# A change to a kernel

A Trainium2 kernel in raw Bass. Each change is traced through the code before it is run; then its result is given, and at the end why.

## The inputs

The reference program's inputs, by name, type and shape:

~~~text
L0_attn_x: float32 [4, 512, 128]
L0_attn_W_in: float32 [128, 128]
L0_attn_b_in: float32 [128]
L0_attn_log_A: float32 [128]
L0_attn_B_vec: float32 [128]
L0_attn_C: float32 [128, 128]
L0_attn_D: float32 [128]
L0_ffn_w_gate: float32 [352, 128]
L0_ffn_w_up: float32 [352, 128]
L0_ffn_w_down: float32 [128, 352]
L1_attn_Wq: float32 [128, 1024]
L1_attn_Wk: float32 [128, 1024]
L1_attn_Wv: float32 [128, 1024]
L1_attn_pre_proj: float32 [16, 16]
L1_attn_post_proj: float32 [16, 16]
L1_attn_mem_k: float32 [16, 16, 64]
L1_attn_mem_v: float32 [16, 16, 64]
L1_attn_Wo: float32 [1024, 128]
L1_attn_bo: float32 [128]
L1_ffn_w12: float32 [8, 256, 128]
L1_ffn_w3: float32 [8, 128, 128]
L1_ffn_shared_w1: float32 [512, 128]
L1_ffn_shared_w2: float32 [512, 128]
L1_ffn_shared_w3: float32 [128, 512]
L1_ffn_router_w: float32 [8, 128]
L1_ffn_expert_bias: float32 [8]
~~~

## The kernel

This version passes the check below. Parts that the changes do not touch are left out, as marked.

~~~python
import concourse.bass as bass
from concourse import mybir
from contextlib import ExitStack
F32 = mybir.dt.float32
I32 = mybir.dt.int32
BF16 = mybir.dt.bfloat16
ALU = mybir.AluOpType
ACT = mybir.ActivationFunctionType
AX = mybir.AxisListType
P = 128
B, T, D = 4, 512, 128
TT = T // P
FI, QB = 352, 16
FCH = [(0, 128), (128, 128), (256, 96)]
H, DH, MEM, TOPK = 16, 64, 16, 64
C = H * DH // P
NE, RH, SH = 8, 128, 4
UNITS = NE + SH
W = MEM + T
NT = [MEM + P * (t + 1) for t in range(TT)]
OFF = [sum(NT[:t]) for t in range(TT)]
STOT = sum(NT)
HEADS = B * H
TURNS = [[(t, 0) for t in range(TT)], [(t, 1) for t in range(1, TT)], [(2, 2), (3, 2), (3, 3)]]
DOWN = 2.0 ** -64
HIDDEN = -2.0 ** -4
LOW = -3e38
REST = 0x7FFFFFFF
WIN = 8
AIM = TOPK - 0.5
GAIN = 0.7
BELOW = -16.0
SAMPLE = (48, 128)
EPS = 1e-5
def mix_jobs():
    return iter(range(10))
def unit(i):
    return divmod(i, UNITS)
def mixed_layers_kernel(nc, xT, W_in, b_in, log_A, B_vec, Cm, Dv, w_gate, w_up, w_down, WqT, WkT, WvT,
                        pre, post, memkT, memvT, Wo, bo, w12T, w3T, s1T, s2T, s3T, rwT, ebias, steer, outT):
    ctx = ExitStack()
    with ctx:
        def sb(name, shape, dt=F32):
            return ctx.enter_context(nc.sbuf_tensor(name, shape, dt))
        def pb(name, cols):
            return ctx.enter_context(nc.psum_tensor(name, [P, cols], F32))
        names = {}
        def sem(name):
            if name not in names:
                names[name] = ctx.enter_context(nc.semaphore(name))
            return names[name]
        ident = sb("ident", [P, P])
# ... lines 53 to 56 left out
        earlier = sb("earlier", [P, NE, NE])
# ... lines 58 to 77 left out
        AT = sb("AT", [P, H, D])
        G = sb("G", [P, H, MEM])
# ... lines 80 to 96 left out
        turned = sb("turned", [P, 7, T])
        hqT = turned[:, 0:6, :].rearrange("p (a k) n -> p a k n", a=2)
        diag = turned[:, 0:B, :]
        Y = [sb(f"Y{i}", [P, W]) for i in range(2)]
        U_st = [turned[:, 3 + i, :].rearrange("p (t d) -> p t d", t=TT) for i in range(2)]
        PT = [turned[:, i, 0:P * len(TURNS[i])] for i in range(3)]
        mem_w = sb("mem_w", [P, TT, H, MEM])
        memT = turned[:, 5:7, :]
        Sx = [sb(f"Sx{i}", [P, TT, W]) for i in range(2)]
        Ex = [sb(f"Ex{i}", [P, TT, W]) for i in range(2)]
# ... lines 107 to 110 left out
        def tiles_of(flat):
            return [flat[:, OFF[t]:OFF[t] + NT[t]] for t in range(TT)]
# ... lines 113 to 116 left out
        cf = [sb(f"cf{i}", [P, 5, TT]) for i in range(2)]
        moved = sb("moved", [P, TT])
        nthr = [[sb(f"nthr{i}_{k}", [P, TT]) for k in range(2)] for i in range(2)]
        signs = [sb(f"signs{i}", [P, TT]) for i in range(2)]
        over = [sb(f"over{i}", [P, TT]) for i in range(2)]
        unread = [sb(f"unread{i}", [P, STOT], BF16) for i in range(2)]
        away = sb("away", [P, TT])
        away2 = sb("away2", [P, TT])
        flips = sb("flips", [P, TT], I32)
# ... lines 126 to 131 left out
        hits = sb("hits", [1, 1 + TT], I32)
# ... lines 133 to 136 left out
        rinv = [sb(f"rinv{i}", [P, TT]) for i in range(2)]
        RT = B * TT
# ... lines 139 to 148 left out
        bA = pb("bA", 512)
        bBC = pb("bBC", 1024)
        bI = pb("bI", 512)
        bE = pb("bE", 512)
# ... lines 153 to 156 left out
        turn_banks = [bF, bG, bI]
        scores_in = [bA[:, 0:NT[0]], bA[:, OFF[1]:OFF[1] + NT[1]], bBC[:, 0:NT[2]], bBC[:, 512 - MEM:1024]]
        hits_in = bA[0:1, 512 - TT * WIN:512]
        octo = quad + [bE[:, :], bF[:, :], bG[:, :], bH[:, :]]
        block = ctx.enter_context(nc.Block())
        mm = nc.tensor.matmul
# ... lines 163 to 178 left out
        LOADED = {k: 16 * len(v) for k, v in loads.items()}
        @block.sync
        def _(sp):
            for b in range(B):
                sp.dma_start(xr[:, b, :], xT[b, :, :]).then_inc(sem(f"x_loaded{b}"), 16)
            for key in ("w_small", "w_qk", "w_fp4", "w_vo", "w_moe"):
                for dst, src in loads[key]:
                    sp.dma_start(dst, src).then_inc(sem(key), 16)
            for b in range(B):
                sp.wait_ge(sem("out_ready"), b + 1)
                sp.dma_start(outT[b, :, :], xc[:, b, :]).then_inc(sem("stored"), 16)
            sp.wait_ge(sem("stored"), 16 * B)
        @block.tensor
        def _(pe):
# ... lines 193 to 211 left out
            def means(q, sequences):
                for b in sequences:
                    if q == 0:
                        pe.wait_ge(sem(f"x_loaded{b}"), 16)
                    elif q < 3:
                        pe.wait_ge(sem("res_ready"), B * (q - 1) + b + 1)
                    else:
                        pe.wait_ge(sem("sum_taken"), b + 1)
                    mm(quad[b], mean_w[:, :], xr[:, b, :], start=True, stop=True).then_inc(sem("ln_mean"), 1)
            def deviations(q):
                for b in range(B):
                    pe.wait_ge(sem("ln_sq"), B * q + b + 1)
                    for t in range(TT):
                        last = mm(quad[b][:, t:t + 1], sq[:, b, t * P:t * P + P], mean_w[:, 0:1], start=True, stop=True)
                    last.then_inc(sem("ln_var"), 1)
                for b in range(B):
                    pe.wait_ge(sem("ln_diag"), B * q + b + 1)
                    mm(quad[b], ones_w[:, :], diag[:, b, :], start=True, stop=True).then_inc(sem("ln_wide"), 1)
# ... lines 230 to 268 left out
            def gate_up(b):
                pe.wait_ge(sem("xqT_copied"), b + 1)
                for t in range(TT):
                    i = TT * b + t
                    if i >= 2:
                        pe.wait_ge(sem("h_tok_done"), i - 1)
                    mm(quad[i % 2][:, 0:FI], sq[:, b, t * P:t * P + P], guT[:, 0, :], start=True, stop=True)
                    mm(quad[2 + i % 2][:, 0:FI], sq[:, b, t * P:t * P + P], guT[:, 1, :], start=True, stop=True).then_inc(sem("gu_done"), 1)
# ... lines 277 to 298 left out
            def keys(g):
                b, h = divmod(g, H)
                if g >= 4:
                    pe.wait_ge(sem("u_copied"), g - 3)
                elif g:
                    pe.wait_ge(sem("y_copied"), g)
                mm(bE[:, :], AT[:, h, :], xn[:, b, :], start=True, stop=True).then_inc(sem("y_done"), 1)
            def projected(g):
                b, h = divmod(g, H)
                pe.wait_ge(sem("y_copied"), min(g + 4, HEADS))
                for jt in range(TT):
                    done = mm(bE[:, jt * P:jt * P + P], xn[:, b, jt * P:jt * P + P], Bw[:, h, :], start=True, stop=True)
                done.then_inc(sem("projected"), 1)
            def scores(g):
                b, h = divmod(g, H)
                k = Y[g % 2]
                pe.wait_ge(sem("g_staged"), g + 1)
                pe.wait_ge(sem("y_copied"), g + 1)
                if g:
                    pe.wait_ge(sem("fetched"), TT * (g - 1) + 2)
                for t in range(TT):
                    x_t = xn[:, b, t * P:t * P + P]
                    if t == 2 and g:
                        pe.wait_ge(sem("fetched"), TT * g)
                    if t < 3:
                        last = mm(scores_in[t], x_t, k[:, 0:NT[t]], start=True, stop=True)
                    else:
                        mm(scores_in[3][:, 0:MEM], x_t, k[:, 0:MEM], start=True, stop=True).then_inc(sem("s_done"), 1)
                        last = mm(scores_in[3][:, MEM:W], x_t, k[:, MEM:W], start=True, stop=True)
                    if t in (1, 3):
                        last.then_inc(sem("s_done"), 1)
            def turn_weights(g):
                for i in (2, 1, 0):
                    pe.wait_ge(sem("normed"), TT * g + (2, 3, 4)[2 - i])
                    for k, (t, jt) in enumerate(TURNS[i]):
                        a = MEM + jt * P
                        last = nc.tensor.transpose(turn_banks[i][:, k * P:k * P + P], Ex[g % 2][:, t, a:a + P], ident[:, :])
                    last.then_inc(sem(f"turned{i}"), 1)
            def values(g):
                b, h = divmod(g, H)
                u = U_st[g % 2]
                pe.wait_ge(sem("u_copied"), g + 1)
                if h == 0 and b:
                    pe.wait_ge(sem("sum_taken"), b)
                for i in (2, 1, 0) if h else (0, 1, 2):
                    pe.wait_ge(sem(f"pt_copied{i}"), g + 1)
                    if i < 2:
                        last = mm(bH[:, i * P:T], u[:, i, :], PT[i], start=h + i == 0, stop=False)
                    else:
                        mm(bH[:, 2 * P:T], u[:, 2, :], PT[2][:, 0:2 * P], start=False, stop=False)
                        last = mm(bH[:, 3 * P:T], u[:, 3, :], PT[2][:, 2 * P:3 * P], start=False, stop=False)
                last.then_inc(sem("pv_done"), 1)
            def found(g):
                pe.wait_ge(sem("pick_ready"), g + 1)
                mm(hits_in, ones_w[:, 0:1], pick[:, :, :], start=True, stop=True).then_inc(sem("hits_ready"), 1)
            def memory_values(b):
                pe.wait_ge(sem("mem_ready"), H * (b + 1))
                for i in range(2):
                    bank = turn_banks[1 + i]
                    for t in range(TT):
                        last = nc.tensor.transpose(bank[:, t * P:t * P + P], mem_w[:, t, 8 * i:8 * i + 8, :], ident[:, :])
                    last.then_inc(sem("memT_done"), 1)
                for i in range(2):
                    pe.wait_ge(sem("memT_copied"), 2 * b + i + 1)
                    last = mm(bH[:, :], Um[:, i, :], memT[:, i, :], start=False, stop=i == 1)
                last.then_inc(sem("att_done"), 1)
            pe.wait_ge(sem("ln_out"), 3 * B)
            for g in range(-4, HEADS + 1):
                if 0 <= g + 2 < HEADS:
                    scores(g + 2)
                if 0 <= g < HEADS:
                    found(g)
                if g == HEADS:
                    pe.wait_ge(sem("fetched"), TT * HEADS)
                    pe.wait_ge(sem("hits_read"), HEADS)
                    means(3, range(B - 1))
                if 0 <= g - 1:
                    turn_weights(g - 1)
                if 0 <= g < HEADS:
                    projected(g)
                if 0 <= g - 1:
                    values(g - 1)
                    if g % H == 0:
                        memory_values(g // H - 1)
                if g + 4 < HEADS:
                    keys(g + 4)
            means(3, (B - 1,))
            deviations(3)
            for b in range(B):
                pe.wait_ge(sem("ln_out"), 3 * B + b + 1)
                for t in range(TT):
                    last = mm(bH[:, (TT * b + t) * NE:(TT * b + t + 1) * NE], xn[:, b, t * P:t * P + P], rw_s[:, :], start=True, stop=True)
            last.then_inc(sem("route_done"), 1)
            def up(i):
                b, u = unit(i)
                if i >= 2:
# ... lines 395 to 403 left out
                mm(quad[i % 2], w1, xn[:, b, :], start=True, stop=True)
                mm(quad[2 + i % 2], w2, xn[:, b, :], start=True, stop=True).then_inc(sem("mo_up"), 1)
                if u == SH - 2:
                    pe.wait_ge(sem("gates_ready"), b + 1)
# ... lines 408 to 423 left out
        def _(act):
            cp = ACT.Copy
            jobs = mix_jobs()
            def mix_copy(k=1):
                for _ in range(k):
                    j = next(jobs)
                    act.wait_ge(sem("mix_done"), j + 1)
                    four = bH[:, :].rearrange("p (h d) -> p h d", h=4)
                    if j < 4:
# ... lines 433 to 440 left out
            def squares(q, sequences):
                for b in sequences:
                    act.wait_ge(sem("ln_xc"), B * q + b + 1)
                    nc.scalar.activation(sq[:, b, :], xc[:, b, :], ACT.Square).then_inc(sem("ln_sq"), 1)
            def diagonals(q):
                for b in range(B):
                    act.wait_ge(sem("ln_inv"), B * q + b + 1)
                    nc.scalar.activation(rstd[:, TT * b:TT * b + TT], rstd[:, TT * b:TT * b + TT], ACT.Sqrt)
                    act.drain()
                    for t in range(TT):
                        last = nc.scalar.activation(diag[:, b, t * P:t * P + P], ident[:, :], cp, scale=rstd[:, TT * b + t:TT * b + t + 1])
                    last.then_inc(sem("ln_diag"), 1)
            act.wait_ge(sem("ident_ready"), 1)
            squares(0, range(B))
            diagonals(0)
            act.wait_ge(sem("w_small"), LOADED["w_small"])
            nc.scalar.activation(negA[:, :], vecs[:, 1:2], ACT.Exp).then_inc(sem("expA"), 1)
            act.wait_ge(sem("bB_ready"), 1)
            for b in range(B):
                act.wait_ge(sem("u_done"), b + 1)
                nc.scalar.activation(sq[:, b, :], quad[b], ACT.Identity, scale=vecs[:, 2:3], bias=bB[:, :]).then_inc(sem("scan_in_ready"), 1)
            mix_copy(3)
            act.wait_ge(sem("w4_turned"), 1)
            for i in range(2):
                nc.scalar.activation(guT[:, i, :], quad[i][:, 0:FI], cp)
# ... lines 466 to 470 left out
            for b in range(B):
                act.wait_ge(sem("xt_done"), b + 1)
                nc.scalar.activation(xc[:, b, :], quad[b], cp).then_inc(sem("x_tok_ready"), 1)
            mix_copy(1)
            for b in range(B):
                act.wait_ge(sem("xqT_done"), b + 1)
                nc.scalar.activation(sq[:, b, :], octo[4 + b % 3], cp).then_inc(sem("xqT_copied"), 1)
                if b < 2:
                    mix_copy(1)
            def silus(b):
                for i in range(TT * b, TT * b + TT):
                    act.wait_ge(sem("gu_done"), i + 1)
                    nc.scalar.activation(hsilu[:, i % 2, :], quad[i % 2][:, 0:FI], ACT.Silu).then_inc(sem("hsilu_ready"), 1)
            silus(0)
            mix_copy(1)
            for b in range(B):
# ... lines 487 to 489 left out
                for k, (o, n) in enumerate(FCH):
                    act.wait_ge(sem("hqT_done"), 3 * b + k + 1)
                    nc.scalar.activation(hqT[0:n, b % 2, k, :], octo[4 + k][0:n, :], cp).then_inc(sem("hqT_copied"), 1)
            squares(2, range(B))
            diagonals(2)
            def key_copy(g):
                act.wait_ge(sem("y_done"), g + 1)
                if g >= 2:
                    act.wait_ge(sem("s_done"), 3 * (g - 1))
                nc.scalar.activation(Y[g % 2][:, MEM:W], bE[:, :], cp).then_inc(sem("y_copied"), 1)
            def tally(g, i):
                if i == 0:
                    act.wait_ge(sem("fetched"), TT * (g + 1))
                act.wait_ge(sem(f"nthr{i}_ready"), g + 1)
                bias = cf[g % 2][:, 0, :] if i == 0 else nthr[g % 2][0][:, :]
                for t in range(TT):
                    last = nc.scalar.activation(unread[0][:, OFF[t]:OFF[t] + NT[t]], Sx[g % 2][:, t, 0:NT[t]], ACT.Sign, bias=bias[:, t:t + 1],
                                                accum_out=signs[i][:, t:t + 1])
                last.then_inc(sem(f"tallied{i}"), 1)
            def count(g):
                act.wait_ge(sem("nthr2_ready"), g + 1)
                for t in range(TT):
                    last = nc.scalar.activation(unread[1][:, OFF[t]:OFF[t] + NT[t]], Sx[g % 2][:, t, 0:NT[t]], ACT.Sign, bias=nthr[g % 2][1][:, t:t + 1],
                                                accum_out=over[g % 2][:, t:t + 1])
                last.then_inc(sem("counted"), 1)
            def weigh(g):
                if g >= 2:
                    act.wait_ge(sem("turned0"), g - 1)
                    act.wait_ge(sem("mem_ready"), g - 1)
                act.wait_ge(sem("nmax_ready"), g + 1)
                for t in range(TT):
                    nc.scalar.activation(Ex[g % 2][:, t, 0:NT[t]], Sx[g % 2][:, t, 0:NT[t]], ACT.Exp,
                                         bias=nmax[g % 2][:, t:t + 1], scale=1 / DOWN).then_inc(sem("exp_done"), 1)
            def turned_copy(g, i):
                act.wait_ge(sem(f"turned{i}"), g + 1)
                if g:
                    act.wait_ge(sem("pv_done"), g)
                nc.scalar.activation(PT[i], turn_banks[i][:, 0:P * len(TURNS[i])], cp).then_inc(sem(f"pt_copied{i}"), 1)
            def memory_copies(b):
                for i in range(2):
                    act.wait_ge(sem("memT_done"), 2 * b + i + 1)
                    nc.scalar.activation(memT[:, i, :], turn_banks[1 + i][:, :], cp).then_inc(sem("memT_copied"), 1)
            for g in range(-3, HEADS + 1):
                if 0 <= g + 1 < HEADS:
                    tally(g + 1, 0)
                if g + 3 < HEADS:
                    key_copy(g + 3)
                if g >= HEADS:
                    squares(3, range(B - 1))
                if 0 <= g - 1:
                    turned_copy(g - 1, 2)
                if 0 <= g + 1 < HEADS:
                    tally(g + 1, 1)
                    weigh(g + 1)
                    count(g + 1)
                if g > 0 and g % H == 0:
                    memory_copies(g // H - 1)
            squares(3, (B - 1,))
            diagonals(3)
            act.wait_ge(sem("route_done"), 1)
            nc.scalar.activation(score[:, :, :], bH[:, 0:RT * NE].rearrange("p (t e) -> p t e", t=RT), ACT.Sigmoid).then_inc(sem("score_ready"), 1)
            for i in range(B * UNITS):
                b, u = unit(i)
                act.wait_ge(sem("mo_up"), i + 1)
                if i >= 2:
                    act.wait_ge(sem("mo_ready"), i - 1)
                nc.scalar.activation(mo_s[:, i % 2, :], quad[i % 2], ACT.Silu).then_inc(sem("mo_silu"), 1)
                if u == SH - 2:
                    act.wait_ge(sem("gT_done"), b + 1)
                    nc.scalar.activation(gT[b % 2][:, :], octo[4][0:3 * NE, :], cp).then_inc(sem("gT_copied"), 1)
        @block.vector
        def _(dve):
            V = nc.vector
# ... lines 563 to 590 left out
            def centre(q, sequences):
                for b in sequences:
                    dve.wait_ge(sem("ln_mean"), B * q + b + 1)
                    V.tensor_tensor(xc[:, b, :], xr[:, b, :], quad[b], ALU.subtract).then_inc(sem("ln_xc"), 1)
            def scale(q):
                for b in range(B):
                    r = rstd[:, TT * b:TT * b + TT]
                    dve.wait_ge(sem("ln_var"), B * q + b + 1)
                    V.tensor_scalar(r, quad[b][:, 0:TT], EPS, None, ALU.add)
                    dve.drain()
                    V.reciprocal(r, r).then_inc(sem("ln_inv"), 1)
                for b in range(B):
                    dve.wait_ge(sem("ln_wide"), B * q + b + 1)
                    V.tensor_tensor(xn[:, b, :], xc[:, b, :], quad[b], ALU.mult).then_inc(sem("ln_out"), 1)
            centre(0, range(B))
            scale(0)
            dve.wait_ge(sem("w_small"), LOADED["w_small"])
            V.tensor_tensor(bB[:, :], vecs[:, 0:1], vecs[:, 2:3], ALU.mult).then_inc(sem("bB_ready"), 1)
            dve.wait_ge(sem("expA"), 1)
            V.tensor_scalar(negA[:, :], negA[:, :], -1.0, None, ALU.mult)
# ... lines 611 to 613 left out
            for b in range(B):
                dve.wait_ge(sem("scan_in_ready"), b + 1)
                V.tensor_tensor_scan(xc[:, b, :], decay[:, :], sq[:, b, :], 0.0, ALU.mult, ALU.add).then_inc(sem("scan_done"), 1)
                V.scalar_tensor_tensor(xr[:, b, :], xn[:, b, :], vecs[:, 3:4], xr[:, b, :], ALU.mult, ALU.add)
            dve.wait_ge(sem("w_fp4"), LOADED["w_fp4"])
# ... lines 619 to 624 left out
            for b in range(B):
                dve.wait_ge(sem("y_ssm"), b + 1)
                V.tensor_tensor(xr[:, b, :], xr[:, b, :], octo[4 + b % 3], ALU.add).then_inc(sem("res_ready"), 1)
            centre(1, range(B))
            scale(1)
# ... lines 630 to 633 left out
            def down_add(b):
                dve.wait_ge(sem("down_done"), b + 1)
                V.tensor_tensor(xr[:, b, :], xr[:, b, :], bE[:, :], ALU.add).then_inc(sem("res_ready"), 1)
            for b in range(B):
                for t in range(TT):
                    i = TT * b + t
                    dve.wait_ge(sem("hsilu_ready"), i + 1)
                    V.tensor_tensor(h_tok[b][:, t, :], hsilu[:, i % 2, :], quad[2 + i % 2][:, 0:FI], ALU.mult).then_inc(sem("h_tok_done"), 1)
                dve.drain()
                quantise(h_tok[b].rearrange("p t f -> p (t f)"), TT * FI).then_inc(sem("hq_ready"), 1)
# ... lines 644 to 649 left out
            dve.wait_ge(sem("w_moe"), LOADED["w_moe"])
            dve.wait_ge(sem("masks_ready"), 1)
            def fetch(g):
                for t in range(TT):
                    if t != 1:
                        dve.wait_ge(sem("s_done"), 3 * g + (1, 0, 2, 3)[t])
                    V.tensor_tensor_reduce(out=Sx[g % 2][:, t, 0:NT[t]], in0=scores_in[t], in1=causal[:, W - NT[t]:W], scale=DOWN, scalar=LOW,
                                           op0=ALU.add, op1=ALU.max, accum_out=rmax[g % 2][:, t:t + 1]).then_inc(sem("fetched"), 1)
            def measure(g):
                x = Sx[g % 2]
                dve.wait_ge(sem("fetched"), TT * g + 1)
                V.tensor_reduce(size[g % 2][:, 0:1], x[:, 0, MEM:MEM + SAMPLE[0]], AX.X, ALU.add, apply_absolute_value=True)
                dve.wait_ge(sem("fetched"), TT * g + 4)
                V.tensor_reduce(size[g % 2][:, 1:TT], x[:, 1:TT, MEM:MEM + SAMPLE[1]], AX.X, ALU.add,
                                apply_absolute_value=True).then_inc(sem("sized"), 1)
            def flip(g):
                dve.wait_ge(sem("counted"), g + 1)
                V.tensor_tensor(away[:, :], over[g % 2][:, :], steer_s[:, 5, :], ALU.add).then_inc(sem("away_ready"), 1)
                dve.wait_ge(sem("away_ready"), g + 1)
                V.tensor_scalar(flips[:, :], away[:, :].bitcast(I32), REST, None, ALU.bitwise_or).then_inc(sem("flips_ready"), 1)
                dve.wait_ge(sem("flips_ready"), g + 1)
                for t in (3, 2, 1, 0):
                    dve.wait_ge(sem("y_ready"), TT * g + 4 - t)
                    V.tensor_scalar(near[t].bitcast(I32), y[g % 2][t].bitcast(I32), flips[:, t:t + 1], None, ALU.bitwise_xor).then_inc(sem("flipped"), 1)
            def nearest(g, tiles):
                for t in tiles:
                    dve.wait_ge(sem("flipped"), TT * g + 4 - t)
                    last = V.max(top[:, t, :], near[t])
                last.then_inc(sem("topped"), 1)
            def read_hits(g):
                dve.wait_ge(sem("hits_ready"), g + 1)
                with nc.allow_low_precision(reason="whole numbers up to 512"):
                    V.tensor_reduce(hits[:, 0:1], hits_in, AX.X, ALU.add).then_inc(sem("hits_read"), 1)
            def turned_copy(g, i):
                dve.wait_ge(sem(f"turned{i}"), g + 1)
                if g:
                    dve.wait_ge(sem("pv_done"), g)
                V.tensor_copy(PT[i], turn_banks[i][:, 0:P * len(TURNS[i])]).then_inc(sem(f"pt_copied{i}"), 1)
            def value_copy(g):
                dve.wait_ge(sem("projected"), g + 1)
                if g >= 2:
                    dve.wait_ge(sem("pv_done"), g - 1)
                V.tensor_copy(U_st[g % 2], bE[:, :].rearrange("p (t d) -> p t d", t=TT)).then_inc(sem("u_copied"), 1)
            def redo_missed(g):
                dve.wait_ge(sem("hits_read"), g + 1)
                with dve.If(dve.value_load(hits[0:1, 0:1]) < TT * P):
                    with nc.allow_low_precision(reason="whole numbers up to 128"):
                        V.tensor_reduce(hits[:, 1:1 + TT], hits_in.rearrange("p (t k) -> p t k", t=TT), AX.X, ALU.add)
                    for t in range(TT):
                        V.tensor_copy(near[t], y[g % 2][t])
                    dve.drain()
                    per_tile = [dve.value_load(hits[0:1, 1 + t:2 + t]) for t in range(TT)]
                    with dve.Fori(0, TOPK // WIN):
                        for t in range(TT):
                            with dve.If(per_tile[t] < P):
                                V.max(top_all[:, :], near[t])
                                dve.drain()
                                V.tensor_copy(yk[:, t:t + 1], top_all[:, WIN - 1:WIN])
                                V.match_replace(near[t], top_all[:, :], near[t], LOW)
                                dve.drain()
            def keep(g):
                for t in range(TT):
                    dve.wait_ge(sem("exp_done"), TT * g + t + 1)
                    V.scalar_tensor_tensor(Ex[g % 2][:, t, 0:NT[t]], y[g % 2][t], yk[:, t:t + 1], Ex[g % 2][:, t, 0:NT[t]],
                                           ALU.is_ge, ALU.mult, accum_out=rsum[:, t:t + 1]).then_inc(sem("kept"), 1)
                dve.wait_ge(sem("kept"), TT * (g + 1))
                V.reciprocal(rinv[g % 2][:, :], rsum[:, :]).then_inc(sem("p_ready"), 1)
            def take_sum(b):
                dve.wait_ge(sem("att_done"), b + 1)
                V.scalar_tensor_tensor(xr[:, b, :], bH[:, :], vecs[:, 4:5], xr[:, b, :], ALU.add, ALU.add).then_inc(sem("sum_taken"), 1)
            def select(g):
                flip(g)
                nearest(g, (3, 2))
                nearest(g, (1, 0))
                read_hits(g)
                dve.wait_ge(sem("topped"), 2 * g + 2)
                V.tensor_tensor(picked_top[:, :, :], pick[:, :, :], top[:, :, :], ALU.mult).then_inc(sem("top_picked"), 1)
                if g:
                    turned_copy(g - 1, 1)
                dve.wait_ge(sem("top_picked"), g + 1)
                V.tensor_reduce(vk[:, :], picked_top[:, :, :], AX.X, ALU.add).then_inc(sem("vk_ready"), 1)
                if g:
                    turned_copy(g - 1, 0)
                dve.wait_ge(sem("vk_ready"), g + 1)
                V.tensor_tensor(yk[:, :].bitcast(I32), vk[:, :].bitcast(I32), flips[:, :], ALU.bitwise_xor).then_inc(sem("yk_ready"), 1)
                redo_missed(g)
                dve.wait_ge(sem("yk_ready"), g + 1)
                keep(g)
            for g in range(-2, HEADS + 1):
                if 0 <= g < HEADS:
                    select(g)
                if g + 2 < HEADS:
                    fetch(g + 2)
                    measure(g + 2)
                if 0 <= g < HEADS:
                    value_copy(g)
                if g > H and g % H == 1:
                    take_sum(g // H - 1)
            turned_copy(HEADS - 1, 1)
            turned_copy(HEADS - 1, 0)
            centre(3, range(B - 1))
            take_sum(B - 1)
            centre(3, (B - 1,))
# ... lines 753 to 780 left out
            def add_out(b):
                dve.wait_ge(sem("mo_down"), UNITS * (b + 1))
                V.tensor_tensor(xc[:, b, :], xr[:, b, :], octo[6 + b % 2], ALU.add).then_inc(sem("out_ready"), 1)
            for i in range(B * UNITS):
                b, u = unit(i)
# ... lines 786 to 804 left out
        def _(pool):
# ... lines 806 to 821 left out
            Gp.tensor_copy(ident_h[:, :], ident[:, :])
            pool.drain().then_inc(sem("masks_ready"), 1)
            for j in mix_jobs():
                if j == 0:
                    for key in ("w_qk", "w_vo"):
                        pool.wait_ge(sem(key), LOADED[key])
                for c in range(C):
                    if j:
                        pool.wait_ge(sem("mix_used"), C * (j - 1) + c + 1)
                    if j < 8:
                        w, m = ((wq_s, pre_s), (wo_s, post_s))[j // 4]
# ... lines 833 to 839 left out
                    last.then_inc(sem("mix_ready"), 1)
            pool.wait_ge(sem("mix_copied"), 10)
            def stage_memory_keys(g):
                if g >= 2:
                    pool.wait_ge(sem("s_done"), 3 * (g - 1))
                Gp.tensor_copy(Y[g % 2][:, 0:MEM], G[:, g % H, :]).then_inc(sem("g_staged"), 1)
            def first_threshold(g):
                ph = g % 2
                pool.wait_ge(sem("sized"), g + 1)
                if g >= 2:
                    pool.wait_ge(sem("counted"), g - 1)
                Gp.tensor_tensor(cf[ph][:, :, :], size[ph][:, :].unsqueeze(1).broadcast_to((P, 5, TT)), steer_s[:, 0:5, :],
                                 ALU.mult).then_inc(sem("nthr0_ready"), 1)
                Gp.tensor_scalar(nmax[ph][:, :], rmax[ph][:, :], -1 / DOWN, None, ALU.mult).then_inc(sem("nmax_ready"), 1)
            def move(g, i):
                ph = g % 2
                pool.wait_ge(sem(f"tallied{i}"), g + 1)
                Gp.tensor_tensor(moved[:, :], signs[i][:, :], cf[ph][:, 2 + i, :], ALU.mult)
                if i == 0:
                    pool.drain()
                    Gp.tensor_tensor(nthr[ph][0][:, :], moved[:, :], cf[ph][:, 1, :], ALU.add).then_inc(sem("nthr1_ready"), 1)
                    pool.drain()
                    Gp.tensor_tensor(cf[ph][:, 4, :], nthr[ph][0][:, :], cf[ph][:, 4, :], ALU.add)
                else:
                    pool.drain()
                    Gp.tensor_tensor(nthr[ph][1][:, :], moved[:, :], cf[ph][:, 4, :], ALU.add)
                    pool.drain().then_inc(sem("nthr2_ready"), 1)
            def shift(g):
                ph = g % 2
                if g >= 2:
                    pool.wait_ge(sem("kept"), TT * (g - 1))
                for t in (3, 2, 1, 0):
                    Gp.tensor_scalar(y[ph][t], Sx[ph][:, t, 0:NT[t]], nthr[ph][1][:, t:t + 1], None, ALU.add).then_inc(sem("y_ready"), 1)
            def pick_last(g):
                pool.wait_ge(sem("away_ready"), g + 1)
                Gp.tensor_tensor(away2[:, :], away[:, :], away[:, :], ALU.mult)
                pool.drain()
                Gp.tensor_tensor(pick[:, :, :], odd2[:, :].unsqueeze(1).broadcast_to((P, TT, WIN)),
                                 away2[:, :].unsqueeze(2).broadcast_to((P, TT, WIN)), ALU.subtract)
                pool.drain()
                Gp.tensor_scalar(pick[:, :, :], pick[:, :, :], 0.0, None, ALU.is_equal).then_inc(sem("pick_ready"), 1)
            def norm(g):
                b, h = divmod(g, H)
                e, r = Ex[g % 2], rinv[g % 2]
                pool.wait_ge(sem("p_ready"), g + 1)
                for t in (3, 2, 1, 0):
                    Gp.tensor_tensor(e[:, t, MEM:NT[t]], e[:, t, MEM:NT[t]], r[:, t:t + 1].broadcast_to((P, NT[t] - MEM)), ALU.mult).then_inc(sem("normed"), 1)
                if h == 0 and b:
                    pool.wait_ge(sem("memT_done"), 2 * b)
                Gp.tensor_tensor(mem_w[:, :, h, :], e[:, :, 0:MEM], r[:, :].unsqueeze(2).broadcast_to((P, TT, MEM)), ALU.mult).then_inc(sem("mem_ready"), 1)
            pool.wait_ge(sem("ln_out"), 3 * B)
            for g in range(-3, HEADS):
                if g >= 0:
                    pick_last(g)
                if 0 <= g + 1 < HEADS:
                    move(g + 1, 0)
                if g + 3 < HEADS:
                    stage_memory_keys(g + 3)
                if 0 <= g + 1 < HEADS:
                    move(g + 1, 1)
                    shift(g + 1)
                if 0 <= g + 2 < HEADS:
                    first_threshold(g + 2)
                if g >= 0:
                    norm(g)
def steering():
    from math import erfc, exp, pi, sqrt
    import numpy as np
    out = np.zeros((P, 6, TT), np.float32)
    for t in range(TT):
        for p in range(P):
            n = MEM + P * t + p + 1
            sigma = sqrt(pi / 2) / SAMPLE[min(t, 1)]
            out[p, 5, t] = NT[t] - 2 * min(n, TOPK) + 1
            if n <= TOPK:
                hidden = -HIDDEN * (SAMPLE[0] - 1 - p)
                out[p, 0:2, t] = -HIDDEN / 2 / hidden if hidden else -BELOW * sigma
                continue
            lo, hi = -8.0, 8.0
            for _ in range(60):
                z = (lo + hi) / 2
                lo, hi = (z, hi) if n * erfc(z / sqrt(2)) / 2 > AIM else (lo, z)
            slope = n * exp(-z * z / 2) / sqrt(2 * pi)
            step = sigma / slope / 2
            shift = NT[t] - 2 * AIM
            out[p, 0:5, t] = -z * sigma, -z * sigma - shift * step, -step, -GAIN * step, -GAIN * step * shift
    return out
def kernel(**inputs):
    import numpy as np
    import concourse.bacc as bacc
    from concourse.bass_utils import run_bass_kernel_spmd
    a = {k: np.asarray(v) for k, v in inputs.items()}
    def col(x):
        return x.reshape(-1, 1)
    def chunked(w):
        return w.reshape(-1, P, w.shape[1]).transpose(1, 0, 2)
    def by_half(w):
        return w.reshape(C, 2, H).transpose(1, 0, 2)
    def mem(m):
        return m.transpose(0, 2, 1).reshape(C, P, MEM).transpose(1, 0, 2)
    arrays = {
        "xT": a["L0_attn_x"].transpose(0, 2, 1), "W_in": a["L0_attn_W_in"], "b_in": col(a["L0_attn_b_in"]),
        "log_A": col(a["L0_attn_log_A"]), "B_vec": col(a["L0_attn_B_vec"]), "C": a["L0_attn_C"], "D": col(a["L0_attn_D"]),
        "w_gate": a["L0_ffn_w_gate"], "w_up": a["L0_ffn_w_up"], "w_down": a["L0_ffn_w_down"],
        "WqT": chunked(a["L1_attn_Wq"].T), "WkT": chunked(a["L1_attn_Wk"].T), "WvT": chunked(a["L1_attn_Wv"].T),
        "pre": by_half(a["L1_attn_pre_proj"]), "post": by_half(a["L1_attn_post_proj"].T),
        "memkT": mem(a["L1_attn_mem_k"]), "memvT": mem(a["L1_attn_mem_v"]), "Wo": chunked(a["L1_attn_Wo"]), "bo": col(a["L1_attn_bo"]),
        "w12T": a["L1_ffn_w12"].transpose(2, 0, 1), "w3T": a["L1_ffn_w3"].transpose(2, 0, 1),
        "s1T": a["L1_ffn_shared_w1"].T, "s2T": a["L1_ffn_shared_w2"].T, "s3T": chunked(a["L1_ffn_shared_w3"].T),
        "rwT": a["L1_ffn_router_w"].T, "ebias": a["L1_ffn_expert_bias"].reshape(1, NE),
        "steer": steering(),
    }
    nc = bacc.Bacc("TRN2", target_bir_lowering=False, num_devices=1)
    feeds, args = {}, []
    for name, v in arrays.items():
        v = np.ascontiguousarray(v)
        feeds[f"in_{name}"] = v
        args.append(nc.dram_tensor(f"in_{name}", v.shape, mybir.dt.from_np(v.dtype), kind="ExternalInput").ap())
    args.append(nc.dram_tensor("outT", (B, D, T), F32, kind="ExternalOutput").ap())
    mixed_layers_kernel(nc, *args)
    r = run_bass_kernel_spmd(nc, [feeds], core_ids=[0])
    return np.ascontiguousarray(r.results[0]["outT"].transpose(0, 2, 1))
~~~

## The check

Each version is built for the chip and then run in the instruction-level simulator with its race detector on. The run must end, and the outputs must be finite and agree with the reference within bounds. A version can fail by a data race, a semaphore race, a deadlock, NaN or inf, wrong values, a read of memory that it has not written, or a refusal by the build. The simulator fills memory that was never written with NaN and refuses most reads of bytes that still belong to an earlier tile.

## Change 1, to the kernel above

~~~diff
--- before.py
+++ after.py
@@ -117,9 +117,11 @@
         cf = [sb(f"cf{i}", [P, 5, TT]) for i in range(2)]
         moved = sb("moved", [P, TT])
         nthr = [[sb(f"nthr{i}_{k}", [P, TT]) for k in range(2)] for i in range(2)]
-        signs = [sb(f"signs{i}", [P, TT]) for i in range(2)]
+        spread = sb("spread", [P, TT, P])
+        above = sb("above", [P, TT])
+        signs = sb("signs", [P, TT])
         over = [sb(f"over{i}", [P, TT]) for i in range(2)]
-        unread = [sb(f"unread{i}", [P, STOT], BF16) for i in range(2)]
+        unread = [sb(f"unread{i}", [P, STOT], BF16) for i in range(3)]
         away = sb("away", [P, TT])
         away2 = sb("away2", [P, TT])
         flips = sb("flips", [P, TT], I32)
@@ -328,11 +330,11 @@
                     if t in (1, 3):
                         last.then_inc(sem("s_done"), 1)
             def turn_weights(g):
+                pe.wait_ge(sem("spread_ready"), g + 1)
                 for i in (2, 1, 0):
-                    pe.wait_ge(sem("normed"), TT * g + (2, 3, 4)[2 - i])
                     for k, (t, jt) in enumerate(TURNS[i]):
                         a = MEM + jt * P
-                        last = nc.tensor.transpose(turn_banks[i][:, k * P:k * P + P], Ex[g % 2][:, t, a:a + P], ident[:, :])
+                        last = mm(turn_banks[i][:, k * P:k * P + P], Ex[g % 2][:, t, a:a + P], spread[:, t, :], start=True, stop=True)
                     last.then_inc(sem(f"turned{i}"), 1)
             def values(g):
                 b, h = divmod(g, H)
@@ -364,10 +366,6 @@
                 last.then_inc(sem("att_done"), 1)
             pe.wait_ge(sem("ln_out"), 3 * B)
             for g in range(-4, HEADS + 1):
-                if 0 <= g + 2 < HEADS:
-                    scores(g + 2)
-                if 0 <= g < HEADS:
-                    found(g)
                 if g == HEADS:
                     pe.wait_ge(sem("fetched"), TT * HEADS)
                     pe.wait_ge(sem("hits_read"), HEADS)
@@ -375,13 +373,16 @@
                 if 0 <= g - 1:
                     turn_weights(g - 1)
                 if 0 <= g < HEADS:
+                    found(g)
                     projected(g)
                 if 0 <= g - 1:
                     values(g - 1)
-                    if g % H == 0:
-                        memory_values(g // H - 1)
+                if 0 <= g + 3 < HEADS:
+                    scores(g + 3)
                 if g + 4 < HEADS:
                     keys(g + 4)
+                if g and g % H == 0:
+                    memory_values(g // H - 1)
             means(3, (B - 1,))
             deviations(3)
             for b in range(B):
@@ -497,19 +498,17 @@
                 if g >= 2:
                     act.wait_ge(sem("s_done"), 3 * (g - 1))
                 nc.scalar.activation(Y[g % 2][:, MEM:W], bE[:, :], cp).then_inc(sem("y_copied"), 1)
-            def tally(g, i):
-                if i == 0:
-                    act.wait_ge(sem("fetched"), TT * (g + 1))
-                act.wait_ge(sem(f"nthr{i}_ready"), g + 1)
-                bias = cf[g % 2][:, 0, :] if i == 0 else nthr[g % 2][0][:, :]
-                for t in range(TT):
-                    last = nc.scalar.activation(unread[0][:, OFF[t]:OFF[t] + NT[t]], Sx[g % 2][:, t, 0:NT[t]], ACT.Sign, bias=bias[:, t:t + 1],
-                                                accum_out=signs[i][:, t:t + 1])
-                last.then_inc(sem(f"tallied{i}"), 1)
+            def tally(g):
+                act.wait_ge(sem("fetched"), TT * (g + 1))
+                act.wait_ge(sem("nthr1_ready"), g + 1)
+                for t in range(TT):
+                    last = nc.scalar.activation(unread[0][:, OFF[t]:OFF[t] + NT[t]], Sx[g % 2][:, t, 0:NT[t]], ACT.Sign, bias=nthr[g % 2][0][:, t:t + 1],
+                                                accum_out=signs[:, t:t + 1])
+                last.then_inc(sem("tallied"), 1)
             def count(g):
                 act.wait_ge(sem("nthr2_ready"), g + 1)
                 for t in range(TT):
-                    last = nc.scalar.activation(unread[1][:, OFF[t]:OFF[t] + NT[t]], Sx[g % 2][:, t, 0:NT[t]], ACT.Sign, bias=nthr[g % 2][1][:, t:t + 1],
+                    last = nc.scalar.activation(unread[2][:, OFF[t]:OFF[t] + NT[t]], Sx[g % 2][:, t, 0:NT[t]], ACT.Sign, bias=nthr[g % 2][1][:, t:t + 1],
                                                 accum_out=over[g % 2][:, t:t + 1])
                 last.then_inc(sem("counted"), 1)
             def weigh(g):
@@ -525,22 +524,30 @@
                 if g:
                     act.wait_ge(sem("pv_done"), g)
                 nc.scalar.activation(PT[i], turn_banks[i][:, 0:P * len(TURNS[i])], cp).then_inc(sem(f"pt_copied{i}"), 1)
+            def value_copy(g):
+                act.wait_ge(sem("projected"), g + 1)
+                if g >= 2:
+                    act.wait_ge(sem("pv_done"), g - 1)
+                nc.scalar.activation(U_st[g % 2], bE[:, :].rearrange("p (t d) -> p t d", t=TT), cp).then_inc(sem("u_copied"), 1)
             def memory_copies(b):
                 for i in range(2):
                     act.wait_ge(sem("memT_done"), 2 * b + i + 1)
                     nc.scalar.activation(memT[:, i, :], turn_banks[1 + i][:, :], cp).then_inc(sem("memT_copied"), 1)
             for g in range(-3, HEADS + 1):
-                if 0 <= g + 1 < HEADS:
-                    tally(g + 1, 0)
                 if g + 3 < HEADS:
                     key_copy(g + 3)
+                if 0 <= g + 1 < HEADS:
+                    tally(g + 1)
                 if g >= HEADS:
                     squares(3, range(B - 1))
                 if 0 <= g - 1:
-                    turned_copy(g - 1, 2)
+                    for i in (2, 1, 0):
+                        turned_copy(g - 1, i)
                 if 0 <= g + 1 < HEADS:
-                    tally(g + 1, 1)
                     weigh(g + 1)
+                if 0 <= g < HEADS:
+                    value_copy(g)
+                if 0 <= g + 1 < HEADS:
                     count(g + 1)
                 if g > 0 and g % H == 0:
                     memory_copies(g // H - 1)
@@ -650,6 +657,9 @@
             dve.wait_ge(sem("w_moe"), LOADED["w_moe"])
             dve.wait_ge(sem("masks_ready"), 1)
             def fetch(g):
+                if g >= 2:
+                    dve.wait_ge(sem("exp_done"), TT * (g - 1))
+                    dve.wait_ge(sem("counted"), g - 1)
                 for t in range(TT):
                     if t != 1:
                         dve.wait_ge(sem("s_done"), 3 * g + (1, 0, 2, 3)[t])
@@ -662,6 +672,12 @@
                 dve.wait_ge(sem("fetched"), TT * g + 4)
                 V.tensor_reduce(size[g % 2][:, 1:TT], x[:, 1:TT, MEM:MEM + SAMPLE[1]], AX.X, ALU.add,
                                 apply_absolute_value=True).then_inc(sem("sized"), 1)
+            def tally(g):
+                dve.wait_ge(sem("thr0_ready"), g + 1)
+                for t in range(TT):
+                    last = V.tensor_scalar(unread[1][:, OFF[t]:OFF[t] + NT[t]], Sx[g % 2][:, t, 0:NT[t]], cf[g % 2][:, 0, t:t + 1], 0.0, ALU.is_ge, ALU.add,
+                                           accum_out=above[:, t:t + 1])
+                last.then_inc(sem("tallied0"), 1)
             def flip(g):
                 dve.wait_ge(sem("counted"), g + 1)
                 V.tensor_tensor(away[:, :], over[g % 2][:, :], steer_s[:, 5, :], ALU.add).then_inc(sem("away_ready"), 1)
@@ -680,16 +696,6 @@
                 dve.wait_ge(sem("hits_ready"), g + 1)
                 with nc.allow_low_precision(reason="whole numbers up to 512"):
                     V.tensor_reduce(hits[:, 0:1], hits_in, AX.X, ALU.add).then_inc(sem("hits_read"), 1)
-            def turned_copy(g, i):
-                dve.wait_ge(sem(f"turned{i}"), g + 1)
-                if g:
-                    dve.wait_ge(sem("pv_done"), g)
-                V.tensor_copy(PT[i], turn_banks[i][:, 0:P * len(TURNS[i])]).then_inc(sem(f"pt_copied{i}"), 1)
-            def value_copy(g):
-                dve.wait_ge(sem("projected"), g + 1)
-                if g >= 2:
-                    dve.wait_ge(sem("pv_done"), g - 1)
-                V.tensor_copy(U_st[g % 2], bE[:, :].rearrange("p (t d) -> p t d", t=TT)).then_inc(sem("u_copied"), 1)
             def redo_missed(g):
                 dve.wait_ge(sem("hits_read"), g + 1)
                 with dve.If(dve.value_load(hits[0:1, 0:1]) < TT * P):
@@ -717,36 +723,31 @@
             def take_sum(b):
                 dve.wait_ge(sem("att_done"), b + 1)
                 V.scalar_tensor_tensor(xr[:, b, :], bH[:, :], vecs[:, 4:5], xr[:, b, :], ALU.add, ALU.add).then_inc(sem("sum_taken"), 1)
-            def select(g):
-                flip(g)
-                nearest(g, (3, 2))
-                nearest(g, (1, 0))
+            def weights(g):
                 read_hits(g)
                 dve.wait_ge(sem("topped"), 2 * g + 2)
                 V.tensor_tensor(picked_top[:, :, :], pick[:, :, :], top[:, :, :], ALU.mult).then_inc(sem("top_picked"), 1)
-                if g:
-                    turned_copy(g - 1, 1)
                 dve.wait_ge(sem("top_picked"), g + 1)
                 V.tensor_reduce(vk[:, :], picked_top[:, :, :], AX.X, ALU.add).then_inc(sem("vk_ready"), 1)
-                if g:
-                    turned_copy(g - 1, 0)
                 dve.wait_ge(sem("vk_ready"), g + 1)
                 V.tensor_tensor(yk[:, :].bitcast(I32), vk[:, :].bitcast(I32), flips[:, :], ALU.bitwise_xor).then_inc(sem("yk_ready"), 1)
                 redo_missed(g)
                 dve.wait_ge(sem("yk_ready"), g + 1)
                 keep(g)
-            for g in range(-2, HEADS + 1):
-                if 0 <= g < HEADS:
-                    select(g)
+            for g in range(-2, HEADS):
+                if g > H and g % H == 1:
+                    take_sum(g // H - 1)
+                if 0 <= g:
+                    flip(g)
+                    nearest(g, (3, 2))
+                    nearest(g, (1, 0))
                 if g + 2 < HEADS:
                     fetch(g + 2)
                     measure(g + 2)
-                if 0 <= g < HEADS:
-                    value_copy(g)
-                if g > H and g % H == 1:
-                    take_sum(g // H - 1)
-            turned_copy(HEADS - 1, 1)
-            turned_copy(HEADS - 1, 0)
+                if 0 <= g:
+                    weights(g)
+                if g + 2 < HEADS:
+                    tally(g + 2)
             centre(3, range(B - 1))
             take_sum(B - 1)
             centre(3, (B - 1,))
@@ -849,21 +850,23 @@
                 if g >= 2:
                     pool.wait_ge(sem("counted"), g - 1)
                 Gp.tensor_tensor(cf[ph][:, :, :], size[ph][:, :].unsqueeze(1).broadcast_to((P, 5, TT)), steer_s[:, 0:5, :],
-                                 ALU.mult).then_inc(sem("nthr0_ready"), 1)
+                                 ALU.mult).then_inc(sem("thr0_ready"), 1)
                 Gp.tensor_scalar(nmax[ph][:, :], rmax[ph][:, :], -1 / DOWN, None, ALU.mult).then_inc(sem("nmax_ready"), 1)
-            def move(g, i):
+            def second_threshold(g):
                 ph = g % 2
-                pool.wait_ge(sem(f"tallied{i}"), g + 1)
-                Gp.tensor_tensor(moved[:, :], signs[i][:, :], cf[ph][:, 2 + i, :], ALU.mult)
-                if i == 0:
-                    pool.drain()
-                    Gp.tensor_tensor(nthr[ph][0][:, :], moved[:, :], cf[ph][:, 1, :], ALU.add).then_inc(sem("nthr1_ready"), 1)
-                    pool.drain()
-                    Gp.tensor_tensor(cf[ph][:, 4, :], nthr[ph][0][:, :], cf[ph][:, 4, :], ALU.add)
-                else:
-                    pool.drain()
-                    Gp.tensor_tensor(nthr[ph][1][:, :], moved[:, :], cf[ph][:, 4, :], ALU.add)
-                    pool.drain().then_inc(sem("nthr2_ready"), 1)
+                pool.wait_ge(sem("tallied0"), g + 1)
+                Gp.tensor_tensor(moved[:, :], above[:, :], cf[ph][:, 2, :], ALU.mult)
+                pool.drain()
+                Gp.tensor_tensor(nthr[ph][0][:, :], moved[:, :], cf[ph][:, 1, :], ALU.add).then_inc(sem("nthr1_ready"), 1)
+                pool.drain()
+                Gp.tensor_tensor(cf[ph][:, 4, :], nthr[ph][0][:, :], cf[ph][:, 4, :], ALU.add)
+            def third_threshold(g):
+                ph = g % 2
+                pool.wait_ge(sem("tallied"), g + 1)
+                Gp.tensor_tensor(moved[:, :], signs[:, :], cf[ph][:, 3, :], ALU.mult)
+                pool.drain()
+                Gp.tensor_tensor(nthr[ph][1][:, :], moved[:, :], cf[ph][:, 4, :], ALU.add)
+                pool.drain().then_inc(sem("nthr2_ready"), 1)
             def shift(g):
                 ph = g % 2
                 if g >= 2:
@@ -878,30 +881,32 @@
                                  away2[:, :].unsqueeze(2).broadcast_to((P, TT, WIN)), ALU.subtract)
                 pool.drain()
                 Gp.tensor_scalar(pick[:, :, :], pick[:, :, :], 0.0, None, ALU.is_equal).then_inc(sem("pick_ready"), 1)
-            def norm(g):
+            def spread_scale(g):
                 b, h = divmod(g, H)
-                e, r = Ex[g % 2], rinv[g % 2]
+                r = rinv[g % 2]
                 pool.wait_ge(sem("p_ready"), g + 1)
-                for t in (3, 2, 1, 0):
-                    Gp.tensor_tensor(e[:, t, MEM:NT[t]], e[:, t, MEM:NT[t]], r[:, t:t + 1].broadcast_to((P, NT[t] - MEM)), ALU.mult).then_inc(sem("normed"), 1)
+                if g:
+                    pool.wait_ge(sem("turned0"), g)
+                Gp.tensor_tensor(spread[:, :, :], ident[:, :].unsqueeze(1).broadcast_to((P, TT, P)),
+                                 r[:, :].unsqueeze(2).broadcast_to((P, TT, P)), ALU.mult).then_inc(sem("spread_ready"), 1)
                 if h == 0 and b:
                     pool.wait_ge(sem("memT_done"), 2 * b)
-                Gp.tensor_tensor(mem_w[:, :, h, :], e[:, :, 0:MEM], r[:, :].unsqueeze(2).broadcast_to((P, TT, MEM)), ALU.mult).then_inc(sem("mem_ready"), 1)
+                Gp.tensor_tensor(mem_w[:, :, h, :], Ex[g % 2][:, :, 0:MEM], r[:, :].unsqueeze(2).broadcast_to((P, TT, MEM)), ALU.mult).then_inc(sem("mem_ready"), 1)
             pool.wait_ge(sem("ln_out"), 3 * B)
             for g in range(-3, HEADS):
+                if 0 <= g + 1 < HEADS:
+                    second_threshold(g + 1)
                 if g >= 0:
                     pick_last(g)
-                if 0 <= g + 1 < HEADS:
-                    move(g + 1, 0)
                 if g + 3 < HEADS:
                     stage_memory_keys(g + 3)
                 if 0 <= g + 1 < HEADS:
-                    move(g + 1, 1)
+                    third_threshold(g + 1)
                     shift(g + 1)
                 if 0 <= g + 2 < HEADS:
                     first_threshold(g + 2)
                 if g >= 0:
-                    norm(g)
+                    spread_scale(g)
 def steering():
     from math import erfc, exp, pi, sqrt
     import numpy as np
@@ -913,16 +918,17 @@
             out[p, 5, t] = NT[t] - 2 * min(n, TOPK) + 1
             if n <= TOPK:
                 hidden = -HIDDEN * (SAMPLE[0] - 1 - p)
-                out[p, 0:2, t] = -HIDDEN / 2 / hidden if hidden else -BELOW * sigma
+                out[p, 1, t] = -HIDDEN / 2 / hidden if hidden else -BELOW * sigma
+                out[p, 0, t] = -out[p, 1, t]
                 continue
             lo, hi = -8.0, 8.0
             for _ in range(60):
                 z = (lo + hi) / 2
                 lo, hi = (z, hi) if n * erfc(z / sqrt(2)) / 2 > AIM else (lo, z)
             slope = n * exp(-z * z / 2) / sqrt(2 * pi)
-            step = sigma / slope / 2
-            shift = NT[t] - 2 * AIM
-            out[p, 0:5, t] = -z * sigma, -z * sigma - shift * step, -step, -GAIN * step, -GAIN * step * shift
+            step = sigma / slope
+            half = GAIN * step / 2
+            out[p, 0:5, t] = z * sigma, AIM * step - z * sigma, -step, -half, half * (2 * AIM - NT[t])
     return out
 def kernel(**inputs):
     import numpy as np
~~~

### Trace

**Step 1. Hunks in order.**
- Allocation: new `spread` [P,4,128], `above`; one `signs`; a third `unread`.
- `turn_weights`: waits `spread_ready`; transposes become `mm` with `spread[:, t, :]` into bF, bG, bI.
- PE loop, trip g: turn_weights(g-1), found(g), projected(g), values(g-1), scores(g+3), keys(g+4), memory_values. Touches bA, bBC, bE, bH, and bF, bG, bI.
- ACT `tally` keeps the second tally only (`tallied`); `count` writes `unread[2]`.
- ACT gains `value_copy` and the `turned_copy` of i = 1 and 0, so it now runs all three; trip g: key_copy(g+3), tally(g+1), copies(g-1), weigh(g+1), value_copy(g), count(g+1).
- DVE `fetch` gains waits on `exp_done`, `counted`; new DVE `tally` (`thr0_ready`, `tallied0`, `above`).
- DVE copies removed; trip g: take_sum, flip/nearest(g), fetch/measure(g+2), weights(g), tally(g+2).
- Pool: `thr0_ready`, `second_threshold`, `third_threshold`, `spread_scale` in place of `norm`; loop reordered.
- `steering` constants rescaled.

**Step 2. Do the first trips deadlock?**
PE trip -4: `g and g % H == 0` gives -4 % 16 = 12, false; keys(0). Trip -3: scores(0) needs `g_staged`≥1 (pool trip -3) and `y_copied`≥1 (ACT trip -3); keys(1). Trip -2: scores(1) needs `fetched`≥2 and ≥4, from fetch(0) in DVE trip -2. Trip -1: scores(2) needs fetch(1), DVE trip -1, no extra wait for g=1; it needs `y_copied`≥3, and key_copy(2) waits `s_done`≥3 and `y_done`≥3, both met; `g_staged`≥3 comes in pool trip -1 after second_threshold(0), which needs DVE tally(0), which needs first_threshold(0) from pool trip -2. All are met.

Trip 0: found(0) waits `pick_ready`; pick_last(0) waits `away_ready` from flip(0), which waits count(0) in ACT trip -1. count(0) needs third_threshold(0), which needs ACT tally(0). No cycle.

**Step 3. Does the steady state close a cycle?**
fetch(g+2) needs scores(g+2) from PE trip g-1, weigh(g) and count(g) from ACT trip g-1. weights(g) needs found(g), which follows turn_weights(g-1), needing spread_scale(g-1) from pool trip g-1. projected(g) waits `y_copied`≥g+4: key_copy(g+3), first in ACT trip g, needs keys(g+3) and `s_done`≥3(g+2), both from earlier PE trips. values(g-1) needs ACT's copies, which follow tally(g+1); that needs second_threshold(g+1), first in pool trip g, needing DVE tally(g+1) of DVE trip g-1. keys(g+4) waits `u_copied`≥g+1: value_copy(g) follows weigh(g+1), waiting `turned0`≥g and `mem_ready`≥g, both available. scores(g+3) waits `g_staged`≥g+4, pool trip g after pick_last(g). Trip 16: memory_values(0) ends the PE trip, spread_scale(16) waits `memT_done`≥2, values(16) in trip 17 waits take_sum(0) at the head of DVE trip 17, which needs `att_done` from trip 16. Trip 64 runs means(3), then turn_weights(63); the DVE loop ends at 63 and centre follows. No deadlock is found.

**Step 4. Bank bA: scores, fetch, found, read_hits.**
NT = [144, 272, 400, 528], OFF[1] = 144. `scores_in[0]` is bA[:, 0:144], `scores_in[1]` is bA[:, 144:416], `hits_in` is bA[0:1, 480:512]. All three lie in one bank, and partition 0 is in quadrant 0, which the score tiles also cover. The Trainium skill, "PSUM — Partial Sum Buffer", states that two engines on one bank and quadrant at once collide even on disjoint columns.

In the old order scores(g+2) preceded found(g) on PE, and on DVE read_hits(g) preceded fetch(g+2), whose reads had to finish before scores(g+3) and hence found(g+1). Question: does the new order keep PE writes and DVE reads of bA apart?

Pair one: found(g) against fetch(g+2), tiles 0 and 1. Take g=0. PE ends trip -1 with scores(2), keys(3), then found(0), whose only wait is `pe.wait_ge(sem("pick_ready"), g + 1)`. The highest `fetched` value PE has waited for is 8, from scores(2): fetch(1), not fetch(2). `pick_ready` comes from pick_last(0), which waits `away_ready`≥1, raised by the first instruction of flip(0). DVE carries on: rest of flip(0), nearest(0) twice, then fetch(2), waiting `exp_done`≥4, `counted`≥1, `s_done`≥7. None of these depends on found(0): `s_done` counts scores(2), issued before found(0). The wait on `hits_ready` sits in weights(0), after fetch(2). So the matmul `mm(hits_in, ...)` writing bA and the `tensor_tensor_reduce` reading `scores_in[0]`, `scores_in[1]` have no semaphore between them in either direction. For g≥1 found(g) also sits behind turn_weights(g-1) and `spread_ready`, which delays it further toward fetch(g+2). This is an unordered bank pair on trips 0 to 61.

Pair two: scores(g+3) against read_hits(g). scores(3) waits `fetched`≥10, two tiles of fetch(2), plus `g_staged`≥4 and `y_copied`≥4. read_hits(0) comes after all of fetch(2) and measure(2) on DVE. values(g-1) needs ACT copies, not weights(g). Nothing makes scores(3) wait on `hits_read`, and read_hits(0) does not wait on `s_done` of scores(3). The PE write of bA[:, 0:416] and the DVE read of bA[0:1, 480:512] are unordered as well, on trips 0 to 60.

**Step 5. Sx overwrite.**
fetch(g+2) writes `Sx[g%2]`. Readers: weigh(g), count(g), covered by the two new waits; ACT tally(g) feeds third_threshold(g) and so count(g); shift(g) is covered by flip(g)'s `y_ready` waits up to 4g+4; measure(g) completes before `sized`, which leads to `thr0_ready`, on which DVE tally(g) waits; DVE tally(g) completes before `tallied0`, which leads to `counted`. Closed.

**Step 6. spread, above, signs, pick.**
`spread` is written whole before `spread_ready`; its rewrite waits `turned0`≥g, the last matmul of turn_weights(g-1), and matmuls complete in program order per the Trainium skill, "TensorE: Matmul & The Clock Gate". `above` is rewritten by tally(g+2) at the end of DVE trip g; its reader second_threshold(g+1) precedes first_threshold(g+2) on pool with drains, and tally waits `thr0_ready`. `signs` is rewritten after `nthr1_ready`≥g+2, which follows third_threshold(g)'s drain. `pick` is rewritten after flip(g+1), which follows weights(g) and its `top_picked` wait. `flips` and `away` are read in weights(g) before flip(g+1).

**Step 7. Turn banks, bE, bH.**
turn_weights(g) follows values(g-1), which waited all `pt_copied` ≥g. memory_values writes bG and bI after values(15) and waits `memT_copied` before trip 17 turns again. bE: keys(g+4) waits value_copy(g), projected(g) waits key_copy(g+3). bH: values(16) waits `sum_taken`. These hold.

**Step 8. Values and legality.**
Ex.T @ diag(rinv) equals the transpose of the normalised weights. Old negated threshold: -zσ - shift·s - s·signs with signs = 2·above - NT and s = step/2 gives -zσ + AIM·step - step·above, matching the new constants; `half` equals the old GAIN·step. The DVE tally has SBUF operands and one fp32 pointer scalar; ACT reads of PSUM are legal. Growth is about 2 KiB plus 2688 bytes per partition; the total cannot be formed, since allocations are left out.

**Step 9. Weighing.**
No deadlock, unwritten read or value error follows from the printed lines. Two pairs of PE writes and DVE reads of bank bA, quadrant 0, have no ordering on any schedule. The first is found(0) against fetch(2); scores(3) against read_hits(0) follows in the same trip. The forecast is a PSUM bank conflict reported as a data race; a build refusal for SBUF space is a smaller possibility.

Verdict before the run: it fails with a data race (chance of passing: 12 in 100).

### Result

The version failed with a data race.

~~~text
PsumBankConflict: PSUM bank conflict (core 0): DVE READ(bA) and the earlier PE WRITE(bA) both use PSUM bank 0, partitions 0-31, and nothing orders them: the earlier instruction is PE instruction #321 and engine DVE is only synchronized with PE instructions through #316.
Prior Instruction I-638 :  PE Matmult wait:S[pick_ready]>=1 out=[dt.float32@bA_set+480:[[512, 1], [1, 32]]] in=[dt.float32@pick_set:[[32, 128], [1, 32]], dt.float32@ones_w_set:[[128, 128], [1, 1]]] start_tensor_calc=True stop_tensor_calc=True tile_size=(128, 32) tile_position=(0, 0)  update:S[hits_ready]++1
Current Instruction I-6402 : DVE TENSOR_TENSOR_REDUCE_ADD_MAX wait:S[s_done]>=7 out=[dt.float32@Sx0_set:[[2112, 128], [1, 144]], dt.float32@rmax0_set:[[4, 128], [1, 1]]] in=[dt.float32@bA_set:[[512, 128], [1, 144]], dt.float32@causal_set+384:[[528, 128], [1, 144]], -300000000000000000000000000000000000000, 0.00000000000000000005421010862427522] isa_opcode=174 verify=True op_name=TENSOR_TENSOR_REDUCE_ADD_MAX rd1_en=True subdim=0 shape=CustomDveShape.TTSS imm2=0.0 row=1 perf_max=0 stateful=False 
~~~

## Why change 1 failed

Another version passed the same check. Against the failing version:

~~~diff
--- before.py
+++ after.py
@@ -694,17 +694,19 @@
                 last.then_inc(sem("topped"), 1)
             def read_hits(g):
                 dve.wait_ge(sem("hits_ready"), g + 1)
+                with nc.allow_low_precision(reason="whole numbers up to 128"):
+                    V.tensor_reduce(hits[:, 0:TT], hits_in.rearrange("p (t k) -> p t k", t=TT), AX.X, ALU.add).then_inc(sem("hits_read"), 1)
+            def add_hits(g):
+                dve.wait_ge(sem("hits_read"), g + 1)
                 with nc.allow_low_precision(reason="whole numbers up to 512"):
-                    V.tensor_reduce(hits[:, 0:1], hits_in, AX.X, ALU.add).then_inc(sem("hits_read"), 1)
+                    V.tensor_reduce(hits[:, TT:TT + 1], hits[:, 0:TT], AX.X, ALU.add).then_inc(sem("hits_added"), 1)
             def redo_missed(g):
-                dve.wait_ge(sem("hits_read"), g + 1)
-                with dve.If(dve.value_load(hits[0:1, 0:1]) < TT * P):
-                    with nc.allow_low_precision(reason="whole numbers up to 128"):
-                        V.tensor_reduce(hits[:, 1:1 + TT], hits_in.rearrange("p (t k) -> p t k", t=TT), AX.X, ALU.add)
+                dve.wait_ge(sem("hits_added"), g + 1)
+                with dve.If(dve.value_load(hits[0:1, TT:TT + 1]) < TT * P):
                     for t in range(TT):
                         V.tensor_copy(near[t], y[g % 2][t])
                     dve.drain()
-                    per_tile = [dve.value_load(hits[0:1, 1 + t:2 + t]) for t in range(TT)]
+                    per_tile = [dve.value_load(hits[0:1, t:t + 1]) for t in range(TT)]
                     with dve.Fori(0, TOPK // WIN):
                         for t in range(TT):
                             with dve.If(per_tile[t] < P):
@@ -724,9 +726,9 @@
                 dve.wait_ge(sem("att_done"), b + 1)
                 V.scalar_tensor_tensor(xr[:, b, :], bH[:, :], vecs[:, 4:5], xr[:, b, :], ALU.add, ALU.add).then_inc(sem("sum_taken"), 1)
             def weights(g):
-                read_hits(g)
                 dve.wait_ge(sem("topped"), 2 * g + 2)
                 V.tensor_tensor(picked_top[:, :, :], pick[:, :, :], top[:, :, :], ALU.mult).then_inc(sem("top_picked"), 1)
+                add_hits(g)
                 dve.wait_ge(sem("top_picked"), g + 1)
                 V.tensor_reduce(vk[:, :], picked_top[:, :, :], AX.X, ALU.add).then_inc(sem("vk_ready"), 1)
                 dve.wait_ge(sem("vk_ready"), g + 1)
@@ -741,6 +743,7 @@
                     flip(g)
                     nearest(g, (3, 2))
                     nearest(g, (1, 0))
+                    read_hits(g)
                 if g + 2 < HEADS:
                     fetch(g + 2)
                     measure(g + 2)
~~~

`found(0)` writes `hits_in`, bA[0:1, 480:512]; `fetch(2)` reads `scores_in[0]`, bA[:, 0:144]. The columns are disjoint, but both lie in bank 0, partitions 0-31. The rule stands in the message and in the Trainium skill, "PSUM — Partial Sum Buffer": two engines must be ordered per bank and quadrant, not per address.

The change moved `read_hits(g)`, the only wait on `hits_ready`, into `weights(g)`, behind `fetch(g + 2)`. I-6402 waits `s_done`>=7 (3·2+1), raised inside `scores(2)`, which PE issues before I-638. I-638 waits only `pick_ready`>=1, which follows the start of `flip(0)`. Neither instruction waits for the other. In the original kernel `select(g)` ran `read_hits(g)` before `fetch(g + 2)`, which protected the same lines.

The repair is a cure. Calling `read_hits(g)` after `nearest` puts `dve.wait_ge(sem("hits_ready"), g + 1)` ahead of `fetch(g + 2)` again. The second fault, `scores(g + 3)` against `read_hits(g)`, goes too: `scores` waits on `fetched` counts raised by later DVE instructions. The repair also removes the read of `hits_in` from `redo_missed`, which would likely have raced with `scores(g + 3)` (not run); `add_hits` reads SBUF only.

By the skill page, an overlap on a chip raises `PSUM_COLLISION` and mostly gives the colliding reader wrong data; how often the two overlap was not run.

The trace in hindsight. The forecast was right. Step 4 decided it: pair one is the reported pair, with `s_done`≥7 and offset 480 as printed. Pair two follows from the code, was not reached by the run, and is absent from the passing version. Step 4 missed a third access, the conditional read of `hits_in` in `redo_missed`.

Step 6 is false in "`flips` and `away` are read in weights(g)": `weights` reads only `flips` of the two. `away` is read by `flip(g)` and by pool's `pick_last(g)`, closed through `pick_ready` and `hits_ready`.

Step 8's space doubt rested on left-out allocations; the build accepted the allocations and the new instructions. The passing version keeps the rescaled constants, but its pass is weak evidence for them, since `redo_missed` recomputes `yk` for tiles where the thresholds miss; the algebra of Step 8 is what supports them.

To carry over. When a change reorders an engine's loop, list every tensor that shares a PSUM bank and quadrant, and check whether a moved wait was also ordering a neighbouring access to other columns of that bank. Include reads inside conditional blocks.
